# A change to a kernel

A Trainium2 kernel in raw Bass. Each change is traced through the code before it is run; then its result is given, and at the end why.

## The inputs

From the reference program:

~~~python
kernel_name = 'mk_dlrm_tower_d1_rec_r8_4ed4d6'
~~~

The reference program's inputs, by name, type and shape:

~~~text
r_dense_features: float32 [2048, 128]
ids: int32 [2048, 26]
tbl_0: float32 [12500, 128]
tbl_1: float32 [1000, 128]
tbl_2: float32 [1250, 128]
tbl_3: float32 [1000, 128]
tbl_4: float32 [1000, 128]
tbl_5: float32 [1000, 128]
tbl_6: float32 [1000, 128]
tbl_7: float32 [12500, 128]
tbl_8: float32 [12500, 128]
tbl_9: float32 [125000, 128]
tbl_10: float32 [1000, 128]
tbl_11: float32 [1250, 128]
tbl_12: float32 [1000, 128]
tbl_13: float32 [12500, 128]
tbl_14: float32 [1000, 128]
tbl_15: float32 [1250, 128]
tbl_16: float32 [1000, 128]
tbl_17: float32 [1000, 128]
tbl_18: float32 [12500, 128]
tbl_19: float32 [12500, 128]
tbl_20: float32 [1000, 128]
tbl_21: float32 [12500, 128]
tbl_22: float32 [12500, 128]
tbl_23: float32 [1000, 128]
tbl_24: float32 [1250, 128]
tbl_25: float32 [1000, 128]
W_top1: float32 [607, 512]
b_top1: float32 [512]
W_top2: float32 [512, 256]
b_top2: float32 [256]
W_top3: float32 [256, 1]
~~~

## The kernel

This version passes the check below.

~~~python
from contextlib import ExitStack
from itertools import accumulate
import concourse.bass as bass
from concourse import mybir
B, F, D = 2048, 26, 128
H1, H2 = 512, 256
NPAIR = F * (F - 1) // 2
ONE_HOT = (1, 3, 4, 5, 6, 10, 12, 14)
ROWS = 1000
GATHERED = tuple(f for f in range(F) if f not in ONE_HOT)
NO, NG = len(ONE_HOT), len(GATHERED)
COLUMNS = GATHERED + ONE_HOT
CH = 256
NCH = B // CH
TILES = CH // 128
GROUPS = CH // 4
FW = F + 1
KT = 8
KP = ROWS // KT
SPLIT = KP // 16 * 16
SCHEDULE = [(step[0], int(step[1:])) for step in (
    "O0 B2 G4 G5 O1 B3 T0 G6 G7 O2 B4 O3 B5 A0 T1 A1 O4 O5 A2 T2 A3 T3 Z0 Z1 T4 T5 Z2 B6 B7 L0 T6 L1 T7 "
    "O6 O7 T8 L2 T9 G0 G1 T10 G2 G3 T11 L3").split()]
SLOT = {step: i for i, step in enumerate(x for x in SCHEDULE if x[0] == "T" or x[0] == "O" and x[1] % 2 == 0)}
SLOTS = len(SLOT)
OH_SLOTS = NO // 2
TR_TABLES = 3
TR_HALF = NG // TR_TABLES
TR_SLOTS = TILES * TR_HALF
G_STEPS = 8
ID_RING = 2
ROW_RING = 8
LANDED = 16 * TR_TABLES
G_BANKS = 4
G_GROUPS = GROUPS // G_BANKS
A_BANKS = -(-F // 8)
PACKS = [(i // 8, (i, i + 2), i // 4 * 4 + 1 + i % 2) for i in range(F - 2) if i % 4 < 2] + \
    [(A_BANKS - 1, (i,), i + 1) for i in (F - 2, F - 1)]
PACK_AT = list(accumulate([len(cols) * (FW - f) for _, cols, f in PACKS], initial=0))
KZ = -(-PACK_AT[-1] // 128)
ZW = KZ * 128
A_USES = A_BANKS + KZ
M_USES = 4
W_LOADS = 16 * (KZ + 6)
def z_inputs():
    rows = []
    for _, cols, f in PACKS:
        for i in cols:
            for j in range(f, FW):
                if j == F:
                    rows.append(D + COLUMNS[i])
                elif j > i:
                    a, b = sorted((COLUMNS[i], COLUMNS[j]))
                    rows.append(D + F + a * (F - 1) - a * (a - 1) // 2 + b - a - 1)
                else:
                    rows.append(-1)
    return rows + [-1] * (ZW - len(rows))
def wait(eng, sem, value):
    if not isinstance(value, int) or value > 0:
        eng.wait_ge(sem, value)
def dlrm_tower(nc, dense_t, ids_gather, ids_one_hot, tables, w1_dense, w1_z, b1, w2, b2, w3, out):
    f32, f32r, i32 = mybir.dt.float32, mybir.dt.float32r, mybir.dt.int32
    ALU, ACT = mybir.AluOpType, mybir.ActivationFunctionType
    ctx = ExitStack()
    with ctx:
        def sb(name, shape, dt=f32):
            return ctx.enter_context(nc.sbuf_tensor(name, shape, dt))
        def banks(name, n):
            return [ctx.enter_context(nc.psum_tensor(f"{name}{i}", [128, 512], f32)) for i in range(n)]
        def sem(name):
            return ctx.enter_context(nc.semaphore(name))
        ident = sb("ident", [128, 128])
        first_row = sb("first_row", [128, 1])
        table_hi = sb("table_hi", [128, NO, KT, D], f32r)
        table_lo = sb("table_lo", [128, NO, KT, D], f32r)
        idx = [sb(f"idx{i}", [128, TILES * NG], i32) for i in range(2)]
        rows = sb("rows", [128, ROW_RING, TR_TABLES, D])
        idb = sb("idb", [128, ID_RING, 2, CH], i32)
        one_hot = [sb(f"one_hot{i}", [128, KT, CH], f32r) for i in range(2)]
        xt = [sb(f"xt{i}", [128, CH]) for i in range(2)]
        et = [sb(f"et{i}", [128, CH * FW]) for i in range(2)]
        gram = sb("gram", [128, GROUPS * F])
        staging = [et[1][:, n * KT * D:(n + 1) * KT * D] for n in range(NO - 2)] + [gram[:, 0:KT * D]]
        table = [t.rearrange("p (k d) -> p k d", k=KT) for t in staging + staging[0:1]]
        w2_raw = staging[1]
        w1_again = staging[2][:, 0:H1]
        z = sb("z", [128, 4, ZW])
        x_parts = [sb(f"x_{part}", [128, CH], f32r) for part in ("hi", "lo")]
        zt_parts = [sb(f"zt_{part}", [128, KZ, CH], f32r) for part in ("hi", "lo")]
        h1_parts = [sb(f"h1_{part}", [128, H1 // 128, CH], f32r) for part in ("hi", "lo")]
        h2 = sb("h2", [128, H2 // 128, CH])
        y = sb("y", [128, B // 128])
        w1_parts = [sb(f"w1_{part}", [128, 1 + KZ, H1], f32r) for part in ("hi", "lo")]
        w1_raw = [t[:, :, :].rearrange("p a b -> p (a b)")[:, i * H1:(i + 1) * H1] for t, n in ((z, KZ), (h2, 1))
                  for i in range(n)]
        w2_parts = [sb(f"w2_{part}", [128, H1 // 128, H2], f32r) for part in ("hi", "lo")]
        w3s = sb("w3s", [128, H2 // 128])
        b1s = sb("b1s", [128, H1 // 128])
        b2s = sb("b2s", [128, H2 // 128])
        et_ps = banks("et_ps", 2)
        g_ps = banks("g_ps", 2)
        a_ps = banks("a_ps", 2)
        m_ps = banks("m_ps", 2)
        idx_in = [sem(f"idx_in{i}") for i in range(2)]
        idb_in = [sem(f"idb_in{i}") for i in range(ID_RING)]
        table_in = [sem(f"table_in{n}") for n in range(NO)]
        xt_in = [sem(f"xt_in{i}") for i in range(2)]
        w_in = sem("w_in")
        consts = sem("consts")
        table_hi_done = sem("table_hi_done")
        table_lo_done = sem("table_lo_done")
        w_ready = sem("w_ready")
        z_cleared = sem("z_cleared")
        g_cleared = sem("g_cleared")
        rows_in = [sem(f"rows_in{j}") for j in range(ROW_RING)]
        oh_ready = sem("oh_ready")
        oh_used = sem("oh_used")
        et_done = sem("et_done")
        et_copied = sem("et_copied")
        xt_copied = sem("xt_copied")
        g_done = sem("g_done")
        g_copied = sem("g_copied")
        a_done = sem("a_done")
        a_free = sem("a_free")
        hi_parts = sem("hi_parts")
        x_split = sem("x_split")
        m_done = sem("m_done")
        h1_split = sem("h1_split")
        m_free = sem("m_free")
        y_out = sem("y_out")
        waits_apart = sem("waits_apart")
        block = ctx.enter_context(nc.Block())
        def apart(eng):
            eng.sem_inc(waits_apart, 1)
        def phases(eng, phase):
            for p in range(2):
                phase(p, p)
            with eng.Fori(1, NCH // 2) as pair:
                phase(2 * pair, 0)
                phase(2 * pair + 1, 1)
            phase(NCH, NCH % 2)
        def lookup(p):
            return not isinstance(p, int) or p < NCH
        def has_last(p):
            return not isinstance(p, int) or p >= 1
        def gram_chunk(p, n):
            if n < G_STEPS // 2:
                return 0 if lookup(p) else None
            return 1 if has_last(p) else None
        @block.sync
        def _(sp):
            def load_indices(p, par):
                wait(sp, et_done, (p - 2) * SLOTS + SLOT["T", TR_SLOTS - 1] + 1)
                sp.dma_start(idx[par][:, :], ids_gather[bass.ds(p, 1), :, :].rearrange("a p n -> (a p) n"))\
                    .then_inc(idx_in[par], 16)
            def load_ids(p, slots=range(OH_SLOTS)):
                for i in slots:
                    wait(sp, oh_ready, p * NO + 2 * (i - ID_RING) + 2)
                    src = ids_one_hot[bass.ds(p, 1), 2 * i:2 * i + 2, :]
                    sp.dma_start(idb[:, i % ID_RING, :, :], src.broadcast_to([128, 2, CH]))\
                        .then_inc(idb_in[i % ID_RING], 16)
            def load_dense(p, par):
                wait(sp, xt_copied, p - 1)
                wait(sp, x_split, p - 1)
                sp.dma_start(xt[par][:, :], dense_t[:, bass.ds(p * CH, CH)]).then_inc(xt_in[par], 16)
            load_indices(0, 0)
            load_ids(0, [0])
            load_dense(0, 0)
            for n, f in enumerate(ONE_HOT):
                if n >= 2:
                    sp.wait_ge(table_in[n - 2], 32)
                if n == NO - 1:
                    sp.wait_ge(table_lo_done, 1)
                src = tables[f].rearrange("(p k) d -> p k d", k=KT)
                sp.dma_start(table[n][0:SPLIT], src[0:SPLIT]).then_inc(table_in[n], 16)
                sp.dma_start(table[n][SPLIT:KP], src[SPLIT:KP]).then_inc(table_in[n], 16)
                if n == 1:
                    load_ids(0, [1])
            load_ids(0, [2])
            load_dense(1, 1)
            sp.dma_start(w1_raw[0], w1_dense[0:D, :]).then_inc(w_in, 16)
            for k in range(KZ):
                sp.dma_start(w1_raw[1 + k], w1_z[k * 128:(k + 1) * 128, :]).then_inc(w_in, 16)
            load_indices(1, 1)
            load_ids(0, [3])
            sp.dma_start(b1s[:, :], b1).then_inc(w_in, 16)
            sp.dma_start(b2s[:, :], b2).then_inc(w_in, 16)
            sp.dma_start(w3s[:, :], w3).then_inc(w_in, 16)
            sp.wait_ge(table_lo_done, 3)
            sp.dma_start(w1_again, w1_dense[D:, :]).then_inc(w_in, 16)
            sp.dma_start(w2_raw.rearrange("p (k n) -> p k n", n=H2), w2.rearrange("(k p) n -> p k n", p=128))\
                .then_inc(w_in, 16)
            load_ids(1)
            with sp.Fori(1, NCH // 2) as pair:
                for par in range(2):
                    load_indices(2 * pair + par, par)
                    load_dense(2 * pair + par, par)
                    load_ids(2 * pair + par)
            sp.wait_ge(m_free, NCH * M_USES + 2)
            sp.dma_start(out, y[:, :]).then_inc(y_out, 16)
            sp.wait_ge(y_out, 16)
        @block.gpsimd
        def _(pool):
            nc.gpsimd.memset(ident[:, :], 0.0).then_inc(consts, 1)
            nc.gpsimd.iota(first_row[:, :], [[0, 1]], base=0, channel_multiplier=KT,
                           allow_small_or_imprecise_dtypes=True).then_inc(consts, 1)
            pool.wait_ge(consts, 2)
            nc.gpsimd.affine_select(out=ident[:, :], in_=ident[:, :], compare_op=ALU.not_equal, fill=1.0,
                                    base=0, pattern=[[-1, 128]], channel_multiplier=1).then_inc(consts, 1)
            def gathers(p, par):
                wait(pool, idx_in[par], (p - par) * 8 + 16)
                for j in range(TR_SLOTS):
                    r = (par * TR_SLOTS + j) % ROW_RING
                    before = SLOT["T", (j - ROW_RING) % TR_SLOTS]
                    wait(pool, et_done, (p * SLOTS if j >= ROW_RING else (p - 1) * SLOTS) + before + 1)
                    apart(pool)
                    t = j // TR_HALF
                    for n in range(TR_TABLES):
                        k = j % TR_HALF * TR_TABLES + n
                        nc.gpsimd.indirect_dma_start(
                            out=rows[:, r, n, :], out_offset=None, in_=tables[GATHERED[k]],
                            in_offset=bass.IndirectOffsetOnAxis(idx[par][:, t * NG + k:t * NG + k + 1], 0))\
                            .then_inc(rows_in[r], 16)
            gathers(0, 0)
            gathers(1, 1)
            with pool.Fori(1, NCH // 2) as pair:
                gathers(2 * pair, 0)
                gathers(2 * pair + 1, 1)
        @block.scalar
        def _(act):
            act.sem_inc(m_free, 2)
            def table_hi_part(n):
                act.wait_ge(table_in[n], 32)
                nc.scalar.copy(table_hi[0:KP, n], table[n][0:KP]).then_inc(table_hi_done, 1)
            for n in range(3):
                table_hi_part(n)
            def phase(p, par):
                if lookup(p):
                    if isinstance(p, int) and p == 1:
                        act.wait_ge(table_lo_done, NO)
                        act.wait_ge(w_ready, 3)
                    wait(act, xt_in[par], (p - par) * 8 + 16)
                    wait(act, g_done, (p - 1) * G_BANKS)
                    e3 = et[par][:, 0:CH * FW].rearrange("d (b f) -> d b f", f=FW)
                    nc.scalar.copy(e3[:, :, F], xt[par][:, :]).then_inc(xt_copied, 1)
                for step in SCHEDULE:
                    kind, n = step
                    if kind == "G" and n % 2 == 1 and gram_chunk(p, n) is not None:
                        bank = n // 2
                        if isinstance(p, int) and p == 0 and n == 1:
                            act.wait_ge(table_lo_done, NO - 1)
                        wait(act, g_done, (p - gram_chunk(p, n)) * G_BANKS + bank + 1)
                        dst = gram[:, :].rearrange("p (f g) -> p g f", f=F)[:, bank * G_GROUPS:(bank + 1) * G_GROUPS, :]
                        src = g_ps[bank % 2][:, 0:G_GROUPS * F].rearrange("p (g f) -> p g f", f=F)
                        nc.scalar.copy(dst, src).then_inc(g_copied, 1)
                    if kind == "L" and n < 2 and has_last(p):
                        if isinstance(p, int) and p == 1 and n == 0:
                            act.wait_ge(w_in, W_LOADS)
                        wait(act, m_done, (p - 1) * M_USES + n + 1)
                        wait(act, h1_split, (p - 1) * 2 + n)
                        for m in (2 * n, 2 * n + 1):
                            for dst in (h1_parts[0][:, m, :], h2[:, m % 2, :]):
                                last = nc.scalar.activation(dst, m_ps[n][:, m % 2 * CH:m % 2 * CH + CH], ACT.Relu,
                                                            bias=b1s[:, m:m + 1])
                        last.then_inc(m_free, 1)
                    if kind == "L" and n == 2 and has_last(p):
                        wait(act, m_done, (p - 1) * M_USES + 3)
                        for m in range(2):
                            last = nc.scalar.activation(h2[:, m, :], m_ps[0][:, m * CH:(m + 1) * CH], ACT.Relu,
                                                        bias=b2s[:, m:m + 1])
                        last.then_inc(m_free, 1)
                    if kind == "L" and n == 3 and has_last(p):
                        wait(act, m_done, (p - 1) * M_USES + 4)
                        nc.scalar.copy(y[:, bass.ds((p - 1) * TILES, TILES)], m_ps[1][:, 0:TILES]).then_inc(m_free, 1)
                    if isinstance(p, int) and p == 0 and kind == "O" and n < NO - 3:
                        table_hi_part(n + 3)
                    if lookup(p) and (kind == "T" or kind == "O" and n % 2 == 1):
                        s = SLOT[step] if kind == "T" else SLOT["O", n - 1]
                        wait(act, et_done, p * SLOTS + s + 1)
                        if kind == "T":
                            t, f = n // TR_HALF, n % TR_HALF * TR_TABLES
                            at, b, width = slice(f, f + TR_TABLES), slice(t * 128, (t + 1) * 128), TR_TABLES * 128
                        else:
                            at, b, width = slice(NG + n - 1, NG + n + 1), slice(0, CH), 2 * CH
                        dst = e3[:, b, at].rearrange("d b f -> d f b")
                        src = et_ps[(par * SLOTS + s) % 2][:, 0:width].rearrange("d (f b) -> d f b", f=at.stop - at.start)
                        nc.scalar.copy(dst, src).then_inc(et_copied, 1)
            phases(act, phase)
        @block.vector
        def _(dve):
            dve.sem_inc(a_free, 2)
            for bank in g_ps:
                nc.vector.memset(bank[:, 0:G_GROUPS * F], 0.0).then_inc(g_cleared, 1)
            def split_parts(parts, src, hi_done, count, done):
                hi, lo = parts
                nc.vector.tensor_copy(hi, src).then_inc(hi_done, 1)
                dve.wait_ge(hi_done, count)
                nc.vector.tensor_tensor(lo, src, hi.bitcast(f32), ALU.subtract).then_inc(done, 1)
            dve.wait_ge(consts, 3)
            def build(p, n):
                if isinstance(p, int) and p == 0:
                    dve.wait_ge(table_hi_done, n + 1)
                    nc.vector.tensor_tensor(table_lo[0:KP, n], table[n][0:KP], table_hi[0:KP, n].bitcast(f32),
                                            ALU.subtract).then_inc(table_lo_done, 1)
                if n % 2 == 0:
                    wait(dve, idb_in[n // 2 % ID_RING], (p * (OH_SLOTS // ID_RING) + n // 2 // ID_RING + 1) * 16)
                    wait(dve, oh_used, p * OH_SLOTS + n // 2)
                else:
                    before = (p * SLOTS if n > 1 else (p - 1) * SLOTS) + SLOT["O", (n - 3) % NO]
                    wait(dve, et_done, before + 1)
                for k in range(KT):
                    last = nc.vector.tensor_scalar(one_hot[n % 2][0:KP, k, :], idb[0:KP, n // 2 % ID_RING, n % 2, :],
                                                   first_row[0:KP, 0:1], float(k), ALU.subtract, ALU.is_equal)
                last.then_inc(oh_ready, 1)
            def phase(p, par):
                if isinstance(p, int) and p == 1:
                    dve.wait_ge(w_in, W_LOADS)
                    split_parts([t[:, :, :] for t in w2_parts], w2_raw.rearrange("p (k n) -> p k n", n=H2),
                                w_ready, 1, w_ready)
                    nc.vector.tensor_tensor(w1_raw[0], w1_raw[0], w1_again, ALU.add).then_inc(w_ready, 1)
                    dve.wait_ge(w_ready, 3)
                    for k in range(1 + KZ):
                        split_parts([t[:, k, :] for t in w1_parts], w1_raw[k], w_ready, 2 * k + 4, w_ready)
                    nc.vector.memset(z[0:GROUPS, :, PACK_AT[-1]:ZW], 0.0).then_inc(z_cleared, 1)
                if lookup(p):
                    build(p, 0)
                    build(p, 1)
                for kind, n in SCHEDULE:
                    if has_last(p):
                        a0 = (p - 1) * A_USES
                        a_bank = a_ps[((1 - par) * A_USES + (A_BANKS if kind == "Z" else 0) + n) % 2]
                        if kind == "G" and n == G_STEPS // 2:
                            wait(dve, et_done, (p - 1) * SLOTS)
                            split_parts([t[:, :] for t in x_parts], xt[1 - par][:, :], hi_parts, (p - 1) * 4 + 1, x_split)
                        if kind == "A":
                            wait(dve, a_done, a0 + n + 1)
                            for at, (bank, cols, f) in zip(PACK_AT, PACKS):
                                if bank == n:
                                    half = cols[0] % 2 * GROUPS
                                    i = cols[0] % 8 // 2
                                    dst = z[0:GROUPS, :, at:at + len(cols) * (FW - f)]
                                    src = a_bank[half:half + GROUPS, :].rearrange("g (i q f) -> g i q f", i=4, q=4)
                                    last = nc.vector.tensor_copy(
                                        dst.rearrange("g q (i f) -> g i q f", i=len(cols)),
                                        src[:, i:i + len(cols), :, f:FW])
                            last.then_inc(a_free, 1)
                        if kind == "Z":
                            wait(dve, a_done, a0 + A_BANKS + n + 1)
                            split_parts([t[:, n, :].rearrange("z (g q) -> z q g", q=4) for t in zt_parts],
                                        a_bank[:, 0:CH].rearrange("z (q g) -> z q g", q=4),
                                        hi_parts, (p - 1) * 4 + n + 2, a_free)
                        if kind == "L" and n < 2:
                            wait(dve, m_free, (p - 1) * M_USES + n + 1 + 2)
                            half = slice(2 * n, 2 * n + 2)
                            nc.vector.tensor_tensor(h1_parts[1][:, half, :], h2[:, :, :],
                                                    h1_parts[0][:, half, :].bitcast(f32), ALU.subtract)\
                                .then_inc(h1_split, 1)
                    if lookup(p) and kind == "B":
                        build(p, n)
            phases(dve, phase)
        @block.tensor
        def _(pe):
            pe.wait_ge(consts, 3)
            pe.wait_ge(g_cleared, 2)
            def phase(p, par):
                for step in SCHEDULE:
                    kind, n = step
                    if kind == "G" and gram_chunk(p, n) is not None:
                        bank = n // 2
                        back = gram_chunk(p, n)
                        if n == 0:
                            last_slot = max(SLOT["T", TR_HALF - 1], SLOT["O", NO - 2])
                            wait(pe, et_copied, p * SLOTS + last_slot + 1)
                            wait(pe, xt_copied, p + 1)
                        if n == G_STEPS // 2:
                            wait(pe, et_copied, p * SLOTS)
                        if n % 2 == 0:
                            wait(pe, g_copied, (p - back) * G_BANKS + bank - 1)
                        e = et[(par + back) % 2]
                        for grp in range(n * GROUPS // G_STEPS, (n + 1) * GROUPS // G_STEPS):
                            for q in range(4):
                                b, c = (4 * grp + q) * FW, grp % G_GROUPS * F
                                last = nc.tensor.matmul(g_ps[bank % 2][32 * q:32 * q + FW, c:c + F], e[:, b:b + FW],
                                                        e[:, b:b + F], start=True, stop=True)
                        if n % 2 == 1:
                            last.then_inc(g_done, 1)
                    if kind == "A" and has_last(p):
                        a0 = (p - 1) * A_USES
                        if n == 0:
                            wait(pe, g_copied, p * G_BANKS)
                        wait(pe, a_free, a0 + n + 1)
                        a_bank = a_ps[((1 - par) * A_USES + n) % 2]
                        apart(pe)
                        for i in range(8 * n, min(8 * n + 8, F), 2):
                            last = nc.tensor.transpose(a_bank[:, i % 8 * 64:i % 8 * 64 + 128],
                                                       gram[:, i * GROUPS:(i + 2) * GROUPS], ident[:, :])
                        last.then_inc(a_done, 1)
                    if kind == "Z" and has_last(p):
                        wait(pe, z_cleared, 1)
                        wait(pe, a_free, (p - 1) * A_USES + A_BANKS + max(n + 1, 2))
                        apart(pe)
                        a_bank = a_ps[((1 - par) * A_USES + A_BANKS + n) % 2]
                        for q in range(4):
                            last = nc.tensor.transpose(a_bank[:, q * GROUPS:(q + 1) * GROUPS],
                                                       z[0:GROUPS, q, n * 128:(n + 1) * 128],
                                                       ident[0:GROUPS, 0:GROUPS])
                        last.then_inc(a_done, 1)
                    if kind == "L" and n < 2 and has_last(p):
                        if isinstance(p, int) and p == 1 and n == 0:
                            pe.wait_ge(w_ready, 3 + 2 * (1 + KZ))
                        wait(pe, m_free, (p - 1) * M_USES + n + 1)
                        wait(pe, x_split, p)
                        for m in (2 * n, 2 * n + 1):
                            dst = m_ps[n][:, m % 2 * CH:m % 2 * CH + CH]
                            for k in range(1 + KZ):
                                if m == 0 and k > 0:
                                    wait(pe, a_free, (p - 1) * A_USES + A_BANKS + k + 2)
                                for a, b in ((0, 0), (1, 0), (0, 1)):
                                    rhs = zt_parts[b][:, k - 1, :] if k else x_parts[b][:, :]
                                    last = nc.tensor.matmul(dst, w1_parts[a][:, k, m * 128:(m + 1) * 128],
                                                            rhs, start=k == 0 and (a, b) == (0, 0),
                                                            stop=k == KZ and (a, b) == (0, 1))
                        last.then_inc(m_done, 1)
                    if kind == "L" and n == 2 and has_last(p):
                        wait(pe, m_free, (p - 1) * M_USES + 2 + 1)
                        wait(pe, h1_split, (p - 1) * 2 + 2)
                        for m in range(2):
                            for k in range(4):
                                for a, b in ((0, 0), (1, 0), (0, 1)):
                                    last = nc.tensor.matmul(m_ps[0][:, m * CH:(m + 1) * CH],
                                                            w2_parts[a][:, k, m * 128:(m + 1) * 128],
                                                            h1_parts[b][:, k, :],
                                                            start=k == 0 and (a, b) == (0, 0),
                                                            stop=k == 3 and (a, b) == (0, 1))
                        last.then_inc(m_done, 1)
                    if kind == "L" and n == 3 and has_last(p):
                        wait(pe, m_free, (p - 1) * M_USES + 3 + 2)
                        for t in range(TILES):
                            for k in range(2):
                                last = nc.tensor.matmul(m_ps[1][:, t:t + 1], h2[:, k, t * 128:(t + 1) * 128],
                                                        w3s[:, k:k + 1], start=k == 0, stop=k == 1)
                        last.then_inc(m_done, 1)
                    if lookup(p) and kind == "T":
                        s = SLOT[step]
                        use, r = divmod(par * TR_SLOTS + n, ROW_RING)
                        ps = et_ps[(par * SLOTS + s) % 2]
                        wait(pe, et_copied, p * SLOTS + s - 1)
                        wait(pe, rows_in[r], (p - par) * (TR_SLOTS * LANDED // ROW_RING) + (use + 1) * LANDED)
                        for i in range(TR_TABLES):
                            last = nc.tensor.transpose(ps[:, i * 128:(i + 1) * 128], rows[:, r, i, :], ident[:, :])
                        last.then_inc(et_done, 1)
                    if lookup(p) and kind == "O":
                        s = SLOT["O", n // 2 * 2]
                        ps = et_ps[(par * SLOTS + s) % 2]
                        if n % 2 == 0:
                            wait(pe, et_copied, p * SLOTS + s - 1)
                        wait(pe, oh_ready, p * NO + n + 1)
                        for k in range(KT):
                            for part in (table_hi, table_lo):
                                last = nc.tensor.matmul(ps[:, n % 2 * CH:n % 2 * CH + CH], part[0:KP, n, k, :],
                                                        one_hot[n % 2][0:KP, k, :],
                                                        start=k == 0 and part is table_hi,
                                                        stop=k == KT - 1 and part is table_lo)
                        last.then_inc((oh_used, et_done)[n % 2], 1)
            phases(pe, phase)
def kernel(**inputs):
    import numpy as np
    import concourse.bacc as bacc
    from concourse.bass_utils import run_bass_kernel_spmd
    nc = bacc.Bacc("TRN2", target_bir_lowering=False, num_devices=1)
    arrays = {}
    def give(name, a):
        a = np.ascontiguousarray(a)
        arrays[name] = a
        return nc.dram_tensor(name, a.shape, mybir.dt.from_np(a.dtype), kind="ExternalInput").ap()
    ids = np.asarray(inputs["ids"])
    gather = ids[:, list(GATHERED)].reshape(NCH, TILES, 128, NG).transpose(0, 2, 1, 3).reshape(NCH, 128, TILES * NG)
    one_hot = ids[:, list(ONE_HOT)].reshape(NCH, CH, NO).transpose(0, 2, 1)
    w1 = np.asarray(inputs["W_top1"])
    z_rows = np.array(z_inputs())
    w1_z = np.zeros((ZW, H1), w1.dtype)
    w1_z[z_rows >= 0] = w1[z_rows[z_rows >= 0]]
    args = [
        give("dense_t", np.asarray(inputs["r_dense_features"]).T),
        give("ids_gather", gather),
        give("ids_one_hot", one_hot),
        [give(f"tbl_{f}_in", np.asarray(inputs[f"tbl_{f}"])) for f in range(F)],
        give("w1_dense", np.concatenate([w1[:D], w1[D + F + NPAIR:]])),
        give("w1_z", w1_z),
        give("b1", np.asarray(inputs["b_top1"]).reshape(H1 // 128, 128).T),
        give("w2", np.asarray(inputs["W_top2"])),
        give("b2", np.asarray(inputs["b_top2"]).reshape(H2 // 128, 128).T),
        give("w3", np.asarray(inputs["W_top3"]).reshape(H2 // 128, 128).T),
    ]
    out = nc.dram_tensor("out", (128, B // 128), mybir.dt.float32, kind="ExternalOutput").ap()
    dlrm_tower(nc, *args, out)
    r = run_bass_kernel_spmd(nc, [arrays], core_ids=[0])
    return r.results[0]["out"].T.reshape(B, 1)
~~~

## The check

Each version is built for the chip and then run in the instruction-level simulator with its race detector on. The run must end, and the outputs must be finite and agree with the reference within bounds. A version can fail by a data race, a semaphore race, a deadlock, NaN or inf, wrong values, a read of memory that it has not written, or a refusal by the build. The simulator fills memory that was never written with NaN and refuses most reads of bytes that still belong to an earlier tile.

## Change 1, to the kernel above

~~~diff
--- before.py
+++ after.py
@@ -122,10 +122,12 @@
         g_copied = sem("g_copied")
         a_done = sem("a_done")
         a_free = sem("a_free")
-        hi_parts = sem("hi_parts")
+        x_hi_done = sem("x_hi_done")
+        zt_hi_done = sem("zt_hi_done")
         x_split = sem("x_split")
         m_done = sem("m_done")
-        h1_split = sem("h1_split")
+        h1_hi_done = sem("h1_hi_done")
+        h1_relu_done = sem("h1_relu_done")
         m_free = sem("m_free")
         y_out = sem("y_out")
         waits_apart = sem("waits_apart")
@@ -257,12 +259,15 @@
                         if isinstance(p, int) and p == 1 and n == 0:
                             act.wait_ge(w_in, W_LOADS)
                         wait(act, m_done, (p - 1) * M_USES + n + 1)
-                        wait(act, h1_split, (p - 1) * 2 + n)
                         for m in (2 * n, 2 * n + 1):
-                            for dst in (h1_parts[0][:, m, :], h2[:, m % 2, :]):
-                                last = nc.scalar.activation(dst, m_ps[n][:, m % 2 * CH:m % 2 * CH + CH], ACT.Relu,
-                                                            bias=b1s[:, m:m + 1])
-                        last.then_inc(m_free, 1)
+                            last = nc.scalar.activation(h1_parts[0][:, m, :], m_ps[n][:, m % 2 * CH:m % 2 * CH + CH],
+                                                        ACT.Relu, bias=b1s[:, m:m + 1])
+                        last.then_inc(h1_hi_done, 1)
+                    if kind == "Z" and has_last(p):
+                        wait(act, a_done, (p - 1) * A_USES + A_BANKS + n + 1)
+                        src = a_ps[((1 - par) * A_USES + A_BANKS + n) % 2][:, 0:CH].rearrange("z (q g) -> z q g", q=4)
+                        nc.scalar.copy(zt_parts[0][:, n, :].rearrange("z (g q) -> z q g", q=4), src)\
+                            .then_inc(zt_hi_done, 1)
                     if kind == "L" and n == 2 and has_last(p):
                         wait(act, m_done, (p - 1) * M_USES + 3)
                         for m in range(2):
@@ -331,7 +336,7 @@
                         a_bank = a_ps[((1 - par) * A_USES + (A_BANKS if kind == "Z" else 0) + n) % 2]
                         if kind == "G" and n == G_STEPS // 2:
                             wait(dve, et_done, (p - 1) * SLOTS)
-                            split_parts([t[:, :] for t in x_parts], xt[1 - par][:, :], hi_parts, (p - 1) * 4 + 1, x_split)
+                            split_parts([t[:, :] for t in x_parts], xt[1 - par][:, :], x_hi_done, p, x_split)
                         if kind == "A":
                             wait(dve, a_done, a0 + n + 1)
                             for at, (bank, cols, f) in zip(PACK_AT, PACKS):
@@ -345,16 +350,22 @@
                                         src[:, i:i + len(cols), :, f:FW])
                             last.then_inc(a_free, 1)
                         if kind == "Z":
-                            wait(dve, a_done, a0 + A_BANKS + n + 1)
-                            split_parts([t[:, n, :].rearrange("z (g q) -> z q g", q=4) for t in zt_parts],
-                                        a_bank[:, 0:CH].rearrange("z (q g) -> z q g", q=4),
-                                        hi_parts, (p - 1) * 4 + n + 2, a_free)
+                            wait(dve, zt_hi_done, (p - 1) * KZ + n + 1)
+                            hi, lo = [t[:, n, :].rearrange("z (g q) -> z q g", q=4) for t in zt_parts]
+                            nc.vector.tensor_tensor(lo, a_bank[:, 0:CH].rearrange("z (q g) -> z q g", q=4),
+                                                    hi.bitcast(f32), ALU.subtract).then_inc(a_free, 1)
                         if kind == "L" and n < 2:
-                            wait(dve, m_free, (p - 1) * M_USES + n + 1 + 2)
+                            wait(dve, m_done, (p - 1) * M_USES + n + 1)
+                            for m in (2 * n, 2 * n + 1):
+                                last = nc.vector.tensor_scalar(h2[:, m % 2, :], m_ps[n][:, m % 2 * CH:m % 2 * CH + CH],
+                                                               b1s[:, m:m + 1], 0.0, ALU.add, ALU.max)
+                            last.then_inc(h1_relu_done, 1)
+                            wait(dve, h1_relu_done, (p - 1) * 2 + n + 1)
+                            wait(dve, h1_hi_done, (p - 1) * 2 + n + 1)
                             half = slice(2 * n, 2 * n + 2)
                             nc.vector.tensor_tensor(h1_parts[1][:, half, :], h2[:, :, :],
                                                     h1_parts[0][:, half, :].bitcast(f32), ALU.subtract)\
-                                .then_inc(h1_split, 1)
+                                .then_inc(m_free, 1)
                     if lookup(p) and kind == "B":
                         build(p, n)
             phases(dve, phase)
@@ -422,10 +433,10 @@
                                                             stop=k == KZ and (a, b) == (0, 1))
                         last.then_inc(m_done, 1)
                     if kind == "L" and n == 2 and has_last(p):
-                        wait(pe, m_free, (p - 1) * M_USES + 2 + 1)
-                        wait(pe, h1_split, (p - 1) * 2 + 2)
                         for m in range(2):
                             for k in range(4):
+                                if m == 0 and k % 2 == 0:
+                                    wait(pe, m_free, (p - 1) * M_USES + k // 2 + 1 + 2)
                                 for a, b in ((0, 0), (1, 0), (0, 1)):
                                     last = nc.tensor.matmul(m_ps[0][:, m * CH:(m + 1) * CH],
                                                             w2_parts[a][:, k, m * 128:(m + 1) * 128],
~~~

### Trace

1. Hunks in order.
- Semaphores: `hi_parts` becomes `x_hi_done` and `zt_hi_done`; `h1_split` becomes `h1_hi_done` and `h1_relu_done`.
- ACT, L0/L1: the `h1_split` wait goes. ACT writes only `h1_parts[0]` from `m_ps[n]` and increments `h1_hi_done`, not `m_free`.
- ACT, Z (new): waits `a_done`, copies `a_ps[...]` into `zt_parts[0][:, n, :]`, increments `zt_hi_done`.
- DVE, G4: the x split counts on `x_hi_done` to value p.
- DVE, Z: waits `zt_hi_done`, reads `a_bank` and `hi`, writes `zt_parts[1]`, increments `a_free`.
- DVE, L0/L1: waits `m_done`, reads `m_ps[n]` into `h2`, waits `h1_relu_done` and `h1_hi_done`, subtracts, increments `m_free`.
- PE, L2: the `h1_split` wait goes; two `m_free` waits now stand inside the k loop.

2. Constants. FW = 27, A_BANKS = 4, M_USES = 4. The paired packs have f = 1, 2, 5, 6, 9, 10, 13, 14, 17, 18, 21, 22, so widths 26+25+22+21+18+17+14+13+10+9+6+5 = 186, doubled 372. The two singles add 2+1, giving 375. KZ = 3, which matches Z0..Z2 and the old count of 4 `hi_parts` per phase. A_USES = 7.

3. `x_hi_done`. The split runs once per phase p = 1..8 with one increment each, and the wait value is p. At p = 1 it waits for 1, at p = 8 for 8. A single incrementer meets each count.

4. The Z path. `a_done` gets 4 increments from A0..A3, then 3 from Z0..Z2. At p = 1 ACT waits 5, 6, 7; at p = 8 it waits 54, 55, 56.
- Bank: ACT uses `((1 - par) * 7 + 4 + n) % 2`, the same expression as PE and DVE. At p = 1 (par 1) that is banks 0, 1, 0; at p = 2 it is 1, 0, 1.
- Do ACT and DVE touch the bank together? DVE waits `zt_hi_done >= (p - 1) * KZ + n + 1`, which is 1, 2, 3 at p = 1 and 22..24 at p = 8. The increment sits on ACT's copy, so the DVE read starts after the ACT read completes.
- Does PE overwrite the bank early? Z2 waits `a_free >= (p-1)*7 + 7`. With the 2 initial counts and 4 from A, value 7 is the DVE Z0 subtract, which follows ACT's Z0 copy.
- Does ACT overwrite `zt_parts[0]` while the previous phase's L1 matmuls read it? `a_done` for Z of phase p comes from PE transposes issued after L1 of phase p-1. The Trainium skill (PSUM — Partial Sum Buffer) states that matmuls start and complete in program order, which closes this.
- Operands: an f32r destination from `nc.scalar.copy` writes SBUF from one PSUM input; the DVE subtract has one PSUM tensor input and one SBUF input. Both are legal.

5. `m_free` accounting. ACT adds 2 at the start. Per phase the increments are now DVE L0, DVE L1, ACT L2, ACT L3, still 4, so the final `NCH * M_USES + 2` = 34 holds.
- At p = 1: DVE L0 gives 3, DVE L1 gives 4, ACT L2 gives 5, ACT L3 gives 6.
- Can increments from two engines swap? ACT L2 waits `m_done >= 3`, from PE L2, which waits 3 at k = 0 and 4 at k = 2. ACT L3 follows ACT L2. DVE L0 at p = 2 needs `m_done >= 5`, from PE L0 waiting `m_free >= 5`.
- Could DVE L0 at p = 2 land before ACT L3 at p = 1, so that value 6 (PE L1's wait) is met by the wrong increment? DVE L0 would need ACT's `h1_hi_done >= 3`, which is later in ACT's stream than L3 of p = 1. The chain fixes the order.

6. PE L2. It overwrites `m_ps[0]` at m = 0, k = 0 after `m_free >= 3`, the DVE L0 subtract. That subtract follows both the DVE relu reads and ACT's reads of `m_ps[0]`, through `h1_relu_done` and `h1_hi_done`. Slices k = 2, 3 of `h1_parts` are read after value 4. Every read has its writer behind a wait.

7. `h2`. DVE L0 at p = 2 writes it after `m_done >= 5`, a PE matmul group later than L3 of p = 1, which read `h2`. ACT L2 writes it after PE L2, which waited on the DVE L1 subtract. At p = 1 `h2` holds `w1_raw[3]`, and the DVE split of it is complete because PE L0 waits `w_ready >= 11` before `m_done` reaches 1.
- DVE L1's relu overwrites `h2` that the L0 subtract read on the same engine. `m_done >= 2` does not depend on that subtract, since PE L1 waits only `m_free >= 2`. Only queue order stands between them, with T6 adding no DVE work. This is a possible same-engine write-after-read.
- `b1s` on DVE: `dve.wait_ge(w_in, W_LOADS)` opens phase 1, so the bias is loaded.

8. L0/L1 on PSUM. Both engines now read the same bank after the same wait.
- ACT: `wait(act, m_done, (p - 1) * M_USES + n + 1)`, then `activation(h1_parts[0][:, m, :], m_ps[n][:, m % 2 * CH:...])`.
- DVE: `wait(dve, m_done, (p - 1) * M_USES + n + 1)`, then `tensor_scalar(h2[:, m % 2, :], m_ps[n][:, m % 2 * CH:...])`.
- At p = 1, n = 0 both wait for `m_done >= 1` and both read `m_ps[0]` columns 0:256, then 256:512, on all 128 partitions. That is one 2 KiB bank, all four quadrants.
- Is either read ordered behind the other? DVE's `h1_hi_done` wait comes after its two `tensor_scalar` reads, so it orders only the subtract. ACT waits on nothing from DVE at L0, since the `h1_split` wait is removed.
- An indirect chain from earlier steps? Before L0, ACT does Z2's copy. DVE does Z2, B6 and B7, and PE L0 itself waits for the DVE Z2 subtract at k = 3 (`a_free >= 9`). None of these places one engine's L0 read after the other's.
- The Trainium skill (PSUM — Partial Sum Buffer) states that any two engines on one bank and quadrant at once raise `PSUM_COLLISION`, a ScalarE read against a VectorE read included, and that colliding readers get wrong data. The two reads are released by one increment and nothing separates them. The same holds for `m_ps[1]` at n = 1 (`m_done >= 2`) and in every phase to p = 8.

9. Deadlock check. ACT's new Z waits sit between T3, T4, T5 in schedule order. PE Z0 needs `a_free >= 6` from DVE A3 only, and PE T4 needs `et_copied` of earlier slots, which ACT issues before Z0. DVE L0 needs ACT L0, which needs PE L0, which needs the DVE Z steps issued earlier. No cycle forms.

10. Weighing. The counts, banks and values close in steps 3 to 6, and no space grows. The unordered ACT and DVE reads of `m_ps[0]` exist on every schedule and are met first, at phase 1, L0. The `h2` write-after-read on DVE comes later, at L1, and is only possible. The forecast is a data race of the PSUM bank conflict kind; the remaining doubt is whether the detector reports a read against a read.

Verdict before the run: it fails with a data race (chance of passing: 17 in 100).

### Result

The version failed with a data race.

~~~text
PsumBankConflict: PSUM bank conflict (core 0): Activation READ(m_ps0) and the earlier DVE READ(m_ps0) both use PSUM bank 6, partitions 0-31, and nothing orders them: the earlier instruction is DVE instruction #171 and engine Activation is only synchronized with DVE instructions through #153.
Prior Instruction I-1442 : DVE TensorScalarPtr out=[dt.float32@h2_set+256:[[512, 128], [1, 256]]] in=[dt.float32@m_ps0_set+256:[[512, 128], [1, 256]], dt.float32@b1s_set+1:[[4, 128], [1, 1]], 0] op0=AluOpType.add reverse0=False op1=AluOpType.max reverse1=False apply_transpose=False is_tensor_scalar_addr=False is_scalar_tensor_tensor=False is_tensor_tensor_scan=False negate_second_output=False  update:S[h1_relu_done]++1
Current Instruction I-914 : ACT Activation wait:S[m_done]>=1 out=[dt.float32r@h1_hi_set:[[1024, 128], [1, 256]]] in=[dt.float32@m_ps0_set:[[512, 128], [1, 256]], dt.float32@b1s_set:[[4, 128], [1, 1]], 1, 0] func=ActivationFunctionType.Relu 
~~~

## Trying a fix

Step 8 found this: DVE #171 (I-1442) reads columns 256:512 of `m_ps0`, bank 6, and ACT's I-914, waiting only `m_done` >= 1, is ordered through DVE #153. DVE must take `h1_hi_done` before reading; step 7's `h2` overwrite gets a wait too.

~~~diff
--- before.py
+++ after.py
@@ -356,5 +356,6 @@
                                                     hi.bitcast(f32), ALU.subtract).then_inc(a_free, 1)
                         if kind == "L" and n < 2:
-                            wait(dve, m_done, (p - 1) * M_USES + n + 1)
+                            wait(dve, m_free, (p - 1) * M_USES + n + 2)
+                            wait(dve, h1_hi_done, (p - 1) * 2 + n + 1)
                             for m in (2 * n, 2 * n + 1):
                                 last = nc.vector.tensor_scalar(h2[:, m % 2, :], m_ps[n][:, m % 2 * CH:m % 2 * CH + CH],
@@ -362,5 +363,4 @@
                             last.then_inc(h1_relu_done, 1)
                             wait(dve, h1_relu_done, (p - 1) * 2 + n + 1)
-                            wait(dve, h1_hi_done, (p - 1) * 2 + n + 1)
                             half = slice(2 * n, 2 * n + 2)
                             nc.vector.tensor_tensor(h1_parts[1][:, half, :], h2[:, :, :],
~~~

`h1_hi_done` follows both ACT reads, which follow `m_done`, so DVE's reads of either bank come third in a chain. The `m_free` wait is 2 or 3 at phase 1; value 3 is the L0 subtract, so `h2` is free before L1. ACT never waits on DVE's same step, so no cycle appears. The remaining risk is an ordering fault in the new Z path that the first stop hid, or a semaphore race on the two-engine `m_free`. Chance of passing: 86 in 100.

The patched version passed the check.

The pass bears out that the check found no fault left once both the bank conflict and the `h2` overwrite had their waits; it was not run on a chip. The patch cures the fault and gives up only the overlap of the ACT and DVE reads of one `m_ps` bank. The added `m_free` wait is redundant at L0, where `h1_hi_done` already implies its value. At L1 no run tested it alone, so its need is not proven.

## Why change 1 failed

The rule is in the Trainium skill (PSUM — Partial Sum Buffer): two engines that access one bank and quadrant at the same time collide, reads and disjoint columns included. Before the change ACT was the only reader of the `m_ps` banks, and DVE took `h2` from SBUF behind `m_free`. A chip would raise `PSUM_COLLISION` and could read wrong data whenever the two reads overlap.

The trace in hindsight. Step 8 decided it, with the right engines, bank, wait value and phase. The result settles step 10's doubt: the detector reports a read against a read, even at disjoint columns.

Step 5 holds: PE L0 at p = 2 waits for 4 + 0 + 1 = 5, and ACT's L0 of p = 2 stands after its L3 of p = 1. Step 9 misplaces one wait: Z0 and Z1 stand between T3 and T4, but Z2 stands after T5; its finding of no cycle is not affected.

Step 7's suspicion, DVE's L1 relu overwriting `h2` after the L0 subtract, was neither confirmed nor refuted. The patched version puts a wait for that subtract's `m_free` increment between them, and no run had the first repair without it.

To carry over. When a change splits the evacuation of a PSUM bank between ScalarE and VectorE, check that, wherever both touch the same bank and quadrant, a chain of waits orders one engine's accesses after the other's have completed. A shared wait on the matmul's semaphore leaves the two reads unordered, even at different columns.
